# A change to a kernel

A Trainium2 kernel in Tile for eight cores. Each change is traced through the code before it is run; then its result is given, and at the end why.

## The inputs

From the reference program:

~~~python
kernel_name = 'mk_macaron_d1_jaxref_r8_382a0a'
~~~

The reference program's inputs, by name, type and shape, before any split over the cores:

~~~text
L0_attn_x: bfloat16 [1, 1024, 256]
L0_attn_Wq: bfloat16 [256, 256]
L0_attn_Wk: bfloat16 [256, 64]
L0_attn_Wv: bfloat16 [256, 64]
L0_attn_Wo: bfloat16 [256, 256]
L0_attn_bo: bfloat16 [256]
L0_ffn_router_weight: bfloat16 [8, 256]
L0_ffn_e_score_correction_bias: bfloat16 [8]
L0_ffn_gate_w: bfloat16 [8, 176, 256]
L0_ffn_up_w: bfloat16 [8, 176, 256]
L0_ffn_down_w: bfloat16 [8, 256, 176]
L0_ffn_shared_gate_w: bfloat16 [352, 256]
L0_ffn_shared_up_w: bfloat16 [352, 256]
L0_ffn_shared_down_w: bfloat16 [256, 352]
~~~

## The kernel

This version passes the check below.

~~~python
import concourse.bass as bass
from concourse import mybir
BF = mybir.dt.bfloat16
F32 = mybir.dt.float32
ACT = mybir.ActivationFunctionType
ALU = mybir.AluOpType
AX = mybir.AxisListType
G8 = [list(range(8))]
NEG = -1.0e30
CORES = ("core_a", "core_b", "hbm")
def input_shard_spec():
    return {
        "L0_attn_x": (None, CORES, None),
        "L0_ffn_gate_w": (CORES, None, None),
        "L0_ffn_up_w": (CORES, None, None),
        "L0_ffn_down_w": (CORES, None, None),
    }
def kernel(tc, ins, outs):
    nc = tc.nc
    out = outs[0][:]
    ins = {k: v[:] for k, v in ins.items()}
    gate_w, up_w, down_w = ins["L0_ffn_gate_w"], ins["L0_ffn_up_w"], ins["L0_ffn_down_w"]
    sgw, suw, sdw = ins["L0_ffn_shared_gate_w"], ins["L0_ffn_shared_up_w"], ins["L0_ffn_shared_down_w"]
    EN = mybir.EngineType
    with (
        tc.sbuf_pool(name="const", bufs=1) as cp,
        tc.sbuf_pool(name="work", bufs=2) as wp,
        tc.psum_pool(name="psR", bufs=4) as psR,
        tc.psum_pool(name="psT", bufs=2) as psT,
        tc.psum_pool(name="psY", bufs=2) as psY,
        tc.manual_schedule(),
    ):
        gn = cp.tile([128, 256], BF, name="gn")
        un = cp.tile([128, 256], BF, name="un")
        ln_ = cp.tile([96, 256], BF, name="lnat")
        dn = cp.tile([128, 2, 176], BF, name="dn")
        x = cp.tile([128, 256], BF, name="x")
        rwn = cp.tile([8, 256], BF, name="rwn")
        biasb = cp.tile([128, 8], BF, name="biasb")
        sgn = cp.tile([128, 2, 256], BF, name="sgn")
        sun = cp.tile([128, 2, 256], BF, name="sun")
        sgl = cp.tile([128, 256], BF, name="sgl")
        sul = cp.tile([128, 256], BF, name="sul")
        sdn = cp.tile([128, 2, 384], BF, name="sdn")
        wq = cp.tile([128, 2, 256], BF, name="wq")
        wk = cp.tile([128, 2, 64], BF, name="wk")
        wv = cp.tile([128, 2, 64], BF, name="wv")
        wo = cp.tile([128, 2, 256], BF, name="wo")
        bo = cp.tile([128, 256], BF, name="bo")
        nc.scalar.dma_start(out=x[:], in_=ins["L0_attn_x"][0])
        nc.sync.dma_start(out=gn[:], in_=gate_w[0, 0:128, :])
        nc.scalar.dma_start(out=un[:], in_=up_w[0, 0:128, :])
        nc.sync.dma_start(out=rwn[:], in_=ins["L0_ffn_router_weight"])
        nc.sync.dma_start(out=dn[:], in_=down_w[0].rearrange("(p j) i -> p j i", j=2))
        nc.scalar.dma_start(out=sun[:], in_=suw[0:256, :].rearrange("(p j) h -> p j h", j=2))
        nc.sync.dma_start(out=sgn[:], in_=sgw[0:256, :].rearrange("(p j) h -> p j h", j=2))
        nc.scalar.dma_start(out=sul[0:96, :], in_=suw[256:352, :])
        nc.sync.dma_start(out=sgl[0:96, :], in_=sgw[256:352, :])
        nc.sync.dma_start(out=ln_[0:48, :], in_=gate_w[0, 128:176, :])
        nc.sync.dma_start(out=ln_[48:96, :], in_=up_w[0, 128:176, :])
        nc.sync.dma_start(out=biasb[:], in_=ins["L0_ffn_e_score_correction_bias"].partition_broadcast(128))
        nc.sync.dma_start(out=sdn[:, :, 0:352], in_=sdw.rearrange("(p j) i -> p j i", j=2))
        nc.scalar.preload_act_table_set("natural_log_exp_and_others")
        def attention_loads():
            for t in (wq, wk, wv, wo, bo):
                nc.gpsimd.memset(t[0:1, 0:1] if len(t.shape) == 2 else t[0:1, 0, 0:1], 0.0)
            nc.sync.dma_start(out=wq[:], in_=ins["L0_attn_Wq"].rearrange("(k p) m -> p k m", p=128))
            nc.sync.dma_start(out=wk[:], in_=ins["L0_attn_Wk"].rearrange("(k p) m -> p k m", p=128))
            nc.sync.dma_start(out=wv[:], in_=ins["L0_attn_Wv"].rearrange("(k p) m -> p k m", p=128))
            nc.sync.dma_start(out=wo[:], in_=ins["L0_attn_Wo"].rearrange("(k p) m -> p k m", p=128))
            nc.sync.dma_start(out=bo[:], in_=ins["L0_attn_bo"].partition_broadcast(128))
        ident = cp.tile([128, 128], BF, name="ident")
        ownG = cp.tile([128, 2, 128], BF, name="ownG")
        ownU = cp.tile([128, 2, 128], BF, name="ownU")
        ownL = cp.tile([128, 16, 2, 2, 3], BF, name="ownL")
        ownD = cp.tile([128, 256], BF, name="ownD")
        ownE = cp.tile([16, 3, 256], BF, name="ownE")
        aG = cp.tile([128, 8, 2, 128], BF, name="aG")
        aU = cp.tile([128, 8, 2, 128], BF, name="aU")
        aL = cp.tile([128, 8, 16, 2, 2, 3], BF, name="aL")
        aD = cp.tile([128, 8, 256], BF, name="aD")
        aE = cp.tile([128, 3, 256], BF, name="aE")
        eps = cp.tile([128, 1], F32, name="eps")
        c256 = cp.tile([128, 128], BF, name="c256")
        ntri = cp.tile([128, 8, 8], F32, name="ntri")
        def ptile():
            return psT.tile([128, 8, 128], BF, name="pt", tag="pt")
        wqp = cp.tile([128, 2, 4, 4, 32], BF, name="wqp")
        wkv = cp.tile([128, 2, 4, 32], BF, name="wkv")
        va = cp.tile([128, 2, 4, 17], BF, name="va")
        mkq = cp.tile([128, 2, 128], BF, name="mkq")
        core0 = cp.tile([128, 8], F32, name="core0")
        negid = cp.tile([128, 128], BF, name="negid")
        ones = cp.tile([128, 1], BF, name="ones")
        x1 = cp.tile([128, 256], F32, name="x1")
        x1b = cp.tile([128, 256], F32, name="x1b")
        weights = tc.collective(replica_groups=G8, shared_outs=[aG[:], aU[:], aL[:], aD[:], aE[:]], sems=5)
        cc1 = weights.__enter__()
        nc.vector.memset(ident[:], 1.0)
        nc.gpsimd.affine_select(out=ident[:], in_=ident[:], compare_op=ALU.is_equal, fill=0.0, base=0, pattern=[[-1, 128]], channel_multiplier=1)
        nc.vector.memset(eps[:], 1e-5)
        nc.vector.memset(c256[:], 1.0 / 256)
        nc.vector.memset(ntri[:], -1e-36)
        nc.vector.memset(sgl[96:128, :], 0.0)
        nc.vector.memset(sul[96:128, :], 0.0)
        nc.vector.memset(sdn[:, :, 352:384], 0.0)
        nc.gpsimd.affine_select(out=ntri[:], in_=ntri[:], compare_op=ALU.is_gt, fill=0.0, base=0, pattern=[[1, 8], [-1, 8]], channel_multiplier=0)
        nc.vector.memset(mkq[:], 1.0)
        nc.vector.memset(core0[:], 0.0)
        nc.vector.memset(core0[:, 0:1], 1.0)
        nc.vector.memset(ones[:], 1.0)
        nc.vector.memset(va[:], 1.0)
        nc.gpsimd.affine_select(out=mkq[:, 0, :], in_=mkq[:, 0, :], compare_op=ALU.is_gt, fill=0.0, base=0, pattern=[[-1, 128]], channel_multiplier=1)
        nc.gpsimd.affine_select(out=mkq[:, 1, :], in_=mkq[:, 1, :], compare_op=ALU.is_ge, fill=0.0, base=0, pattern=[[1, 128]], channel_multiplier=-1)
        pid = nc.vector.partition_id()
        slot = (pid + 7) % 8
        def warm(n):
            warm_ps = psT.tile([128, 512], F32, name="warm", tag="pt")
            for _ in range(n):
                nc.tensor.matmul(warm_ps[:], lhsT=ident[:], rhs=ident[:].unsqueeze(1).to_broadcast([128, 4, 128]), start=True, stop=True)
        def own_in(nat, own):
            pt = ptile()
            for k in range(2):
                nc.tensor.transpose(pt[:, k, :], nat[:, 128 * k : 128 * k + 128], ident[:])
            nc.vector.tensor_copy(own[:], pt[:, 0:2, :])
        def raw_transposed():
            px = ptile()
            for k in range(2):
                nc.tensor.transpose(px[:, k, :], x[:, 128 * k : 128 * k + 128], ident[:])
            return px
        def own_left():
            pt = ptile()
            for k in range(2):
                nc.tensor.transpose(pt[:, k, 0:96], ln_[:, 128 * k : 128 * k + 128], ident[0:96, 0:96])
            for k in range(2):
                nc.vector.tensor_copy(ownL[:, :, k, :, :], pt[:, k, 0:96].rearrange("p (m c i) -> p i m c", m=2, c=3))
        def own_down():
            pt = ptile()
            for j in range(2):
                nc.tensor.transpose(pt[:, j, :], dn[:, j, 0:128], ident[:])
            nc.scalar.copy(ownD[:].rearrange("p (j f) -> p j f", j=2), pt[:, 0:2, :])
        def own_down_left():
            pt = ptile()
            for kk in range(3):
                for j in range(2):
                    nc.tensor.transpose(pt[0:16, 2 * kk + j, :], dn[:, j, 128 + 16 * kk : 144 + 16 * kk], ident[:])
            nc.scalar.copy(ownE[:].rearrange("p k (j f) -> p (k j) f", j=2), pt[0:16, 0:6, :])
        def send_weights():
            cc, s = cc1, cc1.sems
            sends = (
                (aG[:], ownG[:], "R p k f -> S p R k f"),
                (aU[:], ownU[:], "R p k f -> S p R k f"),
                (aL[:].rearrange("p r i k m c -> p r (i k m c)"), ownL[:].rearrange("p i k m c -> p (i k m c)"), "R p f -> S p R f"),
                (aD[:], ownD[:], "R p f -> S p R f"),
                (aE[:], ownE[:], "R p k f -> S (R p) k f"),
            )
            incs = [cc.remote_dma_broadcast_einops(o, i, remote_sem=s[n], repeat=e) for n, (o, i, e) in enumerate(sends)]
            for n, t in enumerate((aG, aU, aL, aD, aE)):
                cc.wait_inc(s[n], incs[n], acquire=[t[:]])
            weights.__exit__(None, None, None)
        def masks():
            nc.vector.tensor_scalar(negid[:], ident[:], NEG, None, op0=ALU.mult)
            nc.vector.tensor_scalar(mkq[:, 1, :], mkq[:, 1, :], core0[:, bass.ds(pid, 1)], None, op0=ALU.max)
        def rstd_of(src):
            st = wp.tile([128, 6], F32, name="st")
            mv = wp.tile([128, 2], F32, name="mv")
            ln = wp.tile([128, 1], F32, name="ln")
            rs = wp.tile([128, 1], F32, name="rs")
            nc.vector.bn_stats(st[:], src)
            nc.vector.bn_aggr(mv[:], st[:])
            nc.scalar.activation(ln[:], mv[:, 1:2], ACT.Ln, bias=eps[:])
            nc.scalar.activation(rs[:], ln[:], ACT.Exp, scale=-0.5)
            return mv, rs
        def transpose2(src, dst):
            n = src.shape[1] // 128
            pt = ptile()
            for k in range(n):
                nc.tensor.transpose(pt[:, k, :], src[:, 128 * k : 128 * k + 128], ident[:])
            nc.vector.tensor_copy(dst, pt[:, 0:n, :])
        nrw = cp.tile([128, 2, 8], F32, name="nrw")
        rT = cp.tile([128, 2, 8], BF, name="rT")
        bias32 = cp.tile([128, 8], F32, name="bias32")
        ident32 = cp.tile([128, 128], F32, name="ident32")
        def router_weights():
            pt = ptile()
            for k in range(2):
                nc.tensor.transpose(pt[:, k, 0:8], rwn[:, 128 * k : 128 * k + 128], ident[0:8, 0:8])
            nc.vector.tensor_copy(rT[:], pt[:, 0:2, 0:8])
            pl = psT.tile([128, 8], F32, name="pl", tag="pt")
            for k in range(2):
                nc.tensor.matmul(pl[:], lhsT=c256[:], rhs=rT[:, k, :], start=(k == 0), stop=(k == 1))
            nc.vector.tensor_tensor(nrw[:], pl[:].unsqueeze(1).to_broadcast([128, 2, 8]), rT[:], op=ALU.subtract)
        sgT = cp.tile([128, 2, 3, 128], BF, name="sgT")
        suT = cp.tile([128, 2, 3, 128], BF, name="suT")
        sdT = cp.tile([128, 3, 256], BF, name="sdT")
        def shared_in(m):
            nat, left, T, copy = ((sgn, sgl, sgT, nc.scalar.copy), (sun, sul, suT, nc.vector.tensor_copy))[m]
            pt = ptile()
            for k in range(2):
                for j in range(2):
                    nc.tensor.transpose(pt[:, 3 * k + j, :], nat[:, j, 128 * k : 128 * k + 128], ident[:])
                nc.tensor.transpose(pt[:, 3 * k + 2, :], left[:, 128 * k : 128 * k + 128], ident[:])
            copy(T[:].rearrange("p k c f -> p (k c) f"), pt[:, 0:6, :])
        def shared_down():
            pt = ptile()
            for j in range(2):
                for c in range(2):
                    nc.tensor.transpose(pt[:, 2 * c + j, :], sdn[:, j, c : 256 : 2], ident[:])
                nc.tensor.transpose(pt[:, 4 + j, :], sdn[:, j, 256:384], ident[:])
            nc.vector.tensor_copy(sdT[:].rearrange("p c (j f) -> p (c j) f", j=2), pt[:, 0:6, :])
        def wtile(m, k, c):
            if c < 8:
                return (aG, aU)[m][:, c, k, :]
            if c < 11:
                return aL[:, :, :, k, m, c - 8].rearrange("p r i -> p (r i)")
            return (sgT, suT)[m][:, k, c - 11, :]
        def dtile(c):
            if c < 8:
                return aD[:, c, :]
            if c < 11:
                return aE[:, c - 8, :]
            return sdT[:, c - 11, :]
        def ffn(src, dst, first):
            xT32 = wp.tile([128, 2, 128], F32, name="xT32")
            xh = wp.tile([128, 256], BF, name="xh")
            xT = wp.tile([128, 2, 128], BF, name="xT")
            ex = wp.tile([128, 8], F32, name="ex")
            if first:
                own_in(gn, ownG)
                router_weights()
                mv, rs = rstd_of(src)
                p32 = raw_transposed()
                nc.vector.tensor_copy(xT32[:], p32[:, 0:2, :])
                own_in(un, ownU)
            else:
                p32 = psT.tile([128, 2, 128], F32, name="p32", tag="pt")
                for k in range(2):
                    nc.tensor.transpose(p32[:, k, :], src[:, 128 * k : 128 * k + 128], ident32[:])
                mv, rs = rstd_of(src)
                nc.scalar.copy(xT32[:], p32[:])
                warm(1)
            nc.vector.tensor_scalar(xh[:], src, mv[:, 0:1], rs[:], op0=ALU.subtract, op1=ALU.mult)
            pl = psT.tile([128, 8], F32, name="pl", tag="pt")
            for k in range(2):
                nc.tensor.matmul(pl[:], lhsT=xT32[:, k, :], rhs=nrw[:, k, :], start=(k == 0), stop=(k == 1))
            if first:
                own_down()
            nc.scalar.activation(ex[:], pl[:], ACT.Exp, scale=rs[:])
            transpose2(xh[:], xT[:])
            if first:
                own_left()
                shared_in(0)
                own_down_left()
                shared_in(1)
                nc.scalar.preload_act_table(ACT.Silu)
                send_weights()
                nc.vector.tensor_copy(bias32[:], biasb[:])
            else:
                nc.scalar.preload_act_table(ACT.Silu)
            groups = ((11, 3), (0, 4), (4, 4), (8, 3))
            pg, pu, hs = {}, {}, {}
            def project(m, gi):
                c0, n = groups[gi]
                p = psR.tile([128, 4, 128], F32, name="pp", tag="r")
                (pg, pu)[m][gi] = p
                for c in range(c0, c0 + n):
                    for k in range(2):
                        nc.tensor.matmul(p[:, c - c0, :], lhsT=wtile(m, k, c), rhs=xT[:, k, :], start=(k == 0), stop=(k == 1))
            sgs, us = {}, {}
            def silu(gi):
                c0, n = groups[gi]
                sgs[gi] = wp.tile([128, 4, 128], BF, name="sg%d" % gi)
                nc.scalar.activation(sgs[gi][:, 0:n, :], pg[gi][:, 0:n, :], ACT.Silu)
            def up_copy(gi):
                c0, n = groups[gi]
                us[gi] = wp.tile([128, 4, 128], BF, name="us%d" % gi)
                nc.scalar.copy(us[gi][:, 0:n, :], pu[gi][:, 0:n, :])
            def gated(gi):
                c0, n = groups[gi]
                hs[gi] = wp.tile([128, 4, 128], BF, name="h%d" % c0)
                nc.vector.tensor_tensor(hs[gi][:, 0:n, :], sgs[gi][:, 0:n, :], us.get(gi, pu[gi])[:, 0:n, :], op=ALU.mult)
            def weighted(gi):
                c0, n = groups[gi]
                w = cwb[:, c0 : c0 + n, :] if c0 < 8 else cwb[:, 8:9, :].to_broadcast([128, 3, 128])
                nc.vector.tensor_tensor(hs[gi][:, 0:n, :], hs[gi][:, 0:n, :], w, op=ALU.mult)
            def down(gi):
                c0, n = groups[gi]
                y, a, b = (ysr[:, 0, :], 11, 13) if gi == 0 else (ysr[:, 1, :], 0, 10)
                for c in range(c0, c0 + n):
                    nc.tensor.matmul(y, lhsT=hs[gi][:, c - c0, :], rhs=dtile(c), start=(c == a), stop=(c == b))
            order = ((0, 0), (1, 0), (0, 1), (0, 2), (1, 1), (1, 2)) if first else ((0, 0), (1, 0), (0, 1), (1, 1), (0, 2), (1, 2))
            for m, gi in order:
                project(m, gi)
            project(0, 3)
            project(1, 3)
            silu(0)
            up_copy(0)
            silu(1)
            up_copy(1)
            silu(2)
            silu(3)
            sc = wp.tile([128, 8], F32, name="sc")
            nc.vector.tensor_scalar(ex[:], ex[:], 1.0, None, op0=ALU.add)
            nc.vector.reciprocal(sc[:], ex[:])
            sf = wp.tile([128, 8], F32, name="sf")
            nc.vector.tensor_tensor(sf[:], sc[:], bias32[:], op=ALU.add)
            gs = wp.tile([128, 4], F32, name="gs")
            nc.vector.tensor_tensor(gs[:], sf[:, 0:8:2], sf[:, 1:8:2], op=ALU.add)
            def rank(v, n):
                df = wp.tile([128, n, n], F32, name="df%d" % n)
                rk = wp.tile([128, n], F32, name="rk%d" % n)
                nc.vector.tensor_tensor(df[:], v.unsqueeze(1).to_broadcast([128, n, n]), v.unsqueeze(2).to_broadcast([128, n, n]), op=ALU.subtract)
                nc.vector.tensor_tensor(df[:], df[:], ntri[:, 0:n, 0:n], op=ALU.is_gt)
                nc.vector.tensor_reduce(rk[:], df[:], axis=AX.X, op=ALU.add)
                return rk
            r4 = rank(gs[:], 4)
            ms = wp.tile([128, 8], F32, name="ms")
            nc.vector.scalar_tensor_tensor(ms[:].rearrange("p (g b) -> p g b", b=2), r4[:].unsqueeze(2).to_broadcast([128, 4, 2]), 2.0, sf[:].rearrange("p (g b) -> p g b", b=2), op0=ALU.is_lt, op1=ALU.mult)
            r8 = rank(ms[:], 8)
            wx = wp.tile([128, 8, 16], BF, name="wx")
            nc.vector.scalar_tensor_tensor(wx[:], r8[:].unsqueeze(2).to_broadcast([128, 8, 16]), 2.0, sc[:].unsqueeze(2).to_broadcast([128, 8, 16]), op0=ALU.is_lt, op1=ALU.mult)
            if first:
                shared_down()
                masks()
            gated(0)
            gated(1)
            cwb = wp.tile([128, 9, 128], BF, name="cwb")
            for c0, n in ((0, 4), (4, 4), (8, 1)):
                pc = psT.tile([128, n, 128], F32, name="pc", tag="pt")
                for c in range(c0, c0 + n):
                    l = wx[:, c, 0:1].to_broadcast([128, 128]) if c < 8 else wx[:].rearrange("p e i -> p (e i)")
                    nc.tensor.matmul(pc[:, c - c0, :], lhsT=l, rhs=ident[:], start=True, stop=True)
                nc.scalar.copy(cwb[:, c0 : c0 + n, :], pc[:])
            w0 = wp.tile([128, 8], F32, name="w0")
            ws = wp.tile([128, 1], F32, name="ws")
            wr = wp.tile([128, 1], F32, name="wr")
            ysr = psY.tile([128, 2, 256], F32, name="ysr", tag="y")
            xs = wp.tile([128, 256], F32, name="xs")
            gated(2)
            nc.vector.scalar_tensor_tensor(w0[:], r8[:], 2.0, sc[:], op0=ALU.is_lt, op1=ALU.mult)
            weighted(1)
            down(0)
            nc.vector.tensor_reduce(ws[:], w0[:], axis=AX.X, op=ALU.add)
            weighted(2)
            nc.vector.tensor_scalar(ws[:], ws[:], 1e-20, 0.8, op0=ALU.add, op1=ALU.mult)
            down(1)
            gated(3)
            nc.vector.reciprocal(wr[:], ws[:])
            weighted(3)
            down(2)
            down(3)
            v = lambda t: t.rearrange("t (j p) -> t j p", j=2)
            nc.vector.scalar_tensor_tensor(v(xs[:]), v(ysr[:, 0, :]), 0.5, src.rearrange("t (p j) -> t j p", j=2), op0=ALU.mult, op1=ALU.add)
            nc.vector.scalar_tensor_tensor(dst.rearrange("t (p j) -> t j p", j=2), v(ysr[:, 1, :]), wr[:], v(xs[:]), op0=ALU.mult, op1=ALU.add)
        def attention_constants():
            nc.gpsimd.memset(wqp[:], 0.0)
            attention_loads()
            nc.gpsimd.tensor_copy(ident32[:], ident[:])
            for k in range(2):
                nc.gpsimd.tensor_scalar(wqp[:, k, :, :, 0:16], wq[:, k, :].rearrange("p (g r d) -> p r g d", g=4, r=4), 0.25, None, op0=ALU.mult)
            nc.gpsimd.tensor_copy(wkv[:, :, :, 0:16], wk[:].rearrange("p k (g d) -> p k g d", g=4))
            nc.gpsimd.tensor_copy(wkv[:, :, :, 16:32], wv[:].rearrange("p k (g d) -> p k g d", g=4))
        ffn(x[:], x1[:], True)
        attention_constants()
        nc.scalar.preload_act_table_set("natural_log_exp_and_others")
        banks = [[]]
        def masked_bank(b, g):
            ps = psR.tile([128, 4, 128], F32, name="ps", tag="r")
            banks[b].append(ps)
            nc.tensor.matmul(ps[:].rearrange("p a f -> p (a f)"), lhsT=negid[:], rhs=mkq[:, b, :].unsqueeze(1).to_broadcast([128, 4, 128]), start=True, stop=False)
        xa = cp.tile([128, 256], BF, name="xa")
        mv, rs = rstd_of(x1[:])
        nc.vector.tensor_scalar(xa[:], x1[:], mv[:, 0:1], rs[:], op0=ALU.subtract, op1=ALU.mult)
        nc.vector.tensor_tensor(x1b[:], x1[:], bo[:], op=ALU.add)
        for g in range(4):
            masked_bank(0, g)
        warm(2)
        xaT = cp.tile([128, 2, 128], BF, name="xaT")
        transpose2(xa[:], xaT[:])
        kv = cp.tile([128, 128], BF, name="kv")
        kvo = cp.tile([128, 128], BF, name="kvo")
        every = cp.tile([128, 8, 128], BF, name="every")
        pk = psT.tile([128, 128], F32, name="pk", tag="pt")
        for k in range(2):
            nc.tensor.matmul(pk[:], lhsT=wkv[:, k, :, :].rearrange("p g d -> p (g d)"), rhs=xaT[:, k, :], start=(k == 0), stop=(k == 1))
        nc.vector.tensor_copy(kvo[:], pk[:])
        with tc.collective(replica_groups=G8, shared_outs=[every[:]], sems=1) as cc:
            (recv,) = cc.sems
            inc = cc.remote_dma_broadcast_einops(every[:], kvo[:], remote_sem=recv, repeat="R p f -> S p R f")
            cc.wait_inc(recv, inc, acquire=[every[:]])
        pq = psT.tile([128, 4, 128], F32, name="pq", tag="pt")
        qT = cp.tile([128, 4, 128], BF, name="qT")
        for r in range(4):
            for k in range(2):
                nc.tensor.matmul(pq[:, r, :], lhsT=wqp[:, k, r, :, :].rearrange("p g d -> p (g d)"), rhs=xaT[:, k, :], start=(k == 0), stop=(k == 1))
        nc.scalar.copy(qT[:, 0:2, :], pq[:, 0:2, :])
        nc.vector.tensor_copy(qT[:, 2:4, :], pq[:, 2:4, :])
        warm(2)
        po = [psY.tile([128, 8, 17], F32, name="po", tag="y") for _ in range(2)]
        pT = cp.tile([128, 2, 4, 4, 128], BF, name="pT")
        def score(b, g):
            o = 32 * g
            nc.tensor.matmul(banks[b][g][:].rearrange("p a f -> p (a f)"), lhsT=(kvo, kv)[b][o : o + 32, :], rhs=qT[o : o + 32, :, :].rearrange("p r f -> p (r f)"), start=False, stop=True, tile_position=(o, 0))
        def weight(b, g):
            nc.scalar.activation(pT[:, b, g, :, :], banks[b][g][:], ACT.Exp)
        def value_rows(b):
            pt = ptile()
            nc.tensor.transpose(pt[:, 0, :], (kvo, kv)[b][:], ident[:])
            nc.vector.tensor_copy(va[:, b, :, 0:16], pt[:, 0, :].rearrange("p (g d) -> p g d", g=4)[:, :, 16:32])
        def values(b, g):
            for r in range(4):
                nc.tensor.matmul(po[g // 2][:, 4 * (g % 2) + r, :], lhsT=pT[:, b, g, r, :], rhs=va[:, b, g, :], start=(b + g % 2 + r == 0), stop=(b + g % 2 + r == 5))
        for g in range(4):
            score(0, g)
        for g in range(4):
            weight(0, g)
        value_rows(0)
        warm(3)
        nc.vector.tensor_copy(kv[:], every[:, bass.ds(slot, 1), :].rearrange("p a f -> p (a f)"))
        banks.append([])
        for g in range(4):
            masked_bank(1, g)
            score(1, g)
            weight(1, g)
        value_rows(1)
        for g in range(4):
            values(0, g)
        rden = cp.tile([128, 16], F32, name="rden")
        at = cp.tile([128, 256], BF, name="at")
        atT = cp.tile([128, 2, 128], BF, name="atT")
        x2 = cp.tile([128, 256], F32, name="x2")
        def normalise(po, hf):
            a = slice(8 * hf, 8 * hf + 8)
            nc.vector.reciprocal(rden[:, a], po[:, :, 16])
            nc.vector.tensor_tensor(at[:, 128 * hf : 128 * hf + 128].rearrange("p (h d) -> p h d", h=8), po[:, :, 0:16], rden[:, a].unsqueeze(2).to_broadcast([128, 8, 16]), op=ALU.mult)
        def project_out(pw, hf):
            pt = ptile()
            nc.tensor.transpose(pt[:, 0, :], at[:, 128 * hf : 128 * hf + 128], ident[:])
            nc.vector.tensor_copy(atT[:, hf, :], pt[:, 0, :])
            nc.tensor.matmul(pw[:], lhsT=atT[:, hf, :], rhs=wo[:, hf, :], start=(hf == 0), stop=(hf == 1))
        rng = cp.tile([128, 16], F32, name="rng")
        far = cp.tile([128, 1], F32, name="far")
        safe = cp.tile([128, 1], BF, name="safe")
        cnt = cp.tile([1, 1], mybir.dt.int32, name="cnt")
        pw = psT.tile([128, 256], F32, name="pw", tag="pt")
        values(1, 0)
        values(1, 1)
        normalise(po[0], 0)
        nc.vector.tensor_tensor(rng[:, 0:8], rden[:, 0:8], po[0][:, :, 16], op=ALU.max)
        warm(1)
        values(1, 2)
        project_out(pw, 0)
        values(1, 3)
        normalise(po[1], 1)
        nc.vector.tensor_tensor(rng[:, 8:16], rden[:, 8:16], po[1][:, :, 16], op=ALU.max)
        nc.vector.tensor_reduce(far[:], rng[:], axis=AX.X, op=ALU.max)
        warm(2)
        pt = ptile()
        nc.tensor.transpose(pt[:, 0, :], at[:, 128:256], ident[:])
        nc.vector.tensor_scalar(safe[:], far[:], 1e25, None, op0=ALU.is_lt)
        nc.vector.tensor_copy(atT[:, 1, :], pt[:, 0, :])
        pc = psT.tile([1, 1], F32, name="pc", tag="pt")
        nc.tensor.matmul(pc[:], lhsT=safe[:], rhs=ones[:], start=True, stop=True)
        nc.tensor.matmul(pw[:], lhsT=atT[:, 1, :], rhs=wo[:, 1, :], start=False, stop=True)
        nc.scalar.copy(cnt[:], pc[:])
        nc.vector.tensor_tensor(x2[:], pw[:], x1b[:], op=ALU.add)
        warm(1)
        nsafe = nc.values_load(cnt[0:1, 0:1], min_val=0, max_val=128, skip_runtime_bounds_check_because="a count of 128 partitions")
        with tc.If(nsafe != 128, preferred_fallthrough_block=False):
            pf = psY.tile([128, 16, 17], F32, name="pf", tag="y")
            for hp in range(8):
                g, r0 = hp // 2, 2 * (hp % 2)
                o = 32 * g
                ps = psR.tile([128, 2, 2, 128], F32, name="pf2", tag="r")
                for b in range(2):
                    nc.tensor.matmul(ps[:, :, b, :], lhsT=mkq[:, b, :], rhs=negid[:].unsqueeze(1).to_broadcast([128, 2, 128]), start=(b == 0), stop=False)
                for b in range(2):
                    ks = (kvo, kv)[b][o : o + 32, :]
                    for a in range(2):
                        nc.tensor.matmul(ps[:, a, b, :], lhsT=qT[o : o + 32, r0 + a, :], rhs=ks, start=False, stop=(a + b == 2), tile_position=(o, 0))
                nm = wp.tile([128, 2], F32, name="nm")
                nc.vector.tensor_reduce(nm[:], ps[:].rearrange("p a b f -> p a (b f)"), axis=AX.X, op=ALU.max)
                nc.vector.tensor_scalar(nm[:], nm[:], -1.0, None, op0=ALU.mult)
                pe = wp.tile([128, 2, 2, 128], BF, name="pe")
                for a in range(2):
                    nc.scalar.activation(pe[:, a, :, :], ps[:, a, :, :], ACT.Exp, bias=nm[:, a : a + 1])
                pt = ptile()
                for a in range(2):
                    for b in range(2):
                        nc.tensor.transpose(pt[:, 2 * a + b, :], pe[:, a, b, :], ident[:])
                pet = wp.tile([128, 4, 128], BF, name="pet")
                nc.vector.tensor_copy(pet[:], pt[:, 0:4, :])
                for a in range(2):
                    for b in range(2):
                        nc.tensor.matmul(pf[:, 4 * g + r0 + a, :], lhsT=pet[:, 2 * a + b, :], rhs=va[:, b, g, :], start=(b == 0), stop=(b == 1))
            pw = psT.tile([128, 256], F32, name="pw2", tag="pt")
            for hf in range(2):
                normalise(pf[:, 8 * hf : 8 * hf + 8, :], hf)
                project_out(pw, hf)
            nc.vector.tensor_tensor(x2[:], pw[:], x1b[:], op=ALU.add)
        x3 = cp.tile([128, 256], BF, name="x3")
        ffn(x2[:], x3[:], False)
        allx = cp.tile([128, 8, 256], BF, name="allx")
        with tc.collective(replica_groups=G8, shared_outs=[allx[:]], sems=2) as cc:
            for i in range(2):
                a = slice(64 * i, 64 * i + 64)
                inc = cc.remote_dma_broadcast_einops(allx[a], x3[a, :], remote_sem=cc.sems[i], repeat="R p f -> S p R f")
                cc.wait_inc(cc.sems[i], inc, acquire=[allx[a]])
        o = out[0].rearrange("(r p) f -> p r f", p=128)
        nc.sync.dma_start(out=o[0:64], in_=allx[0:64])
        nc.scalar.dma_start(out=o[64:128], in_=allx[64:128])
~~~

## The check

Each version is built for the chip and then run in the instruction-level simulator with its race detector on. The run must end, and the outputs must be finite and agree with the reference within bounds. A version can fail by a data race, a semaphore race, a deadlock, NaN or inf, wrong values, a read of memory that it has not written, or a refusal by the build. The simulator fills memory that was never written with NaN and refuses most reads of bytes that still belong to an earlier tile. Tile gives a tile its slot at its first write; tiles of one tag take their slots in the order in which the code first writes them, while other ready work may be reordered; a deadlock over slots is found when the kernel is built.

## Change 1, to the kernel above

~~~diff
--- before.py
+++ after.py
@@ -83,8 +83,8 @@
         eps = cp.tile([128, 1], F32, name="eps")
         c256 = cp.tile([128, 128], BF, name="c256")
         ntri = cp.tile([128, 8, 8], F32, name="ntri")
-        def ptile():
-            return psT.tile([128, 8, 128], BF, name="pt", tag="pt")
+        def ptile(y=False):
+            return (psY if y else psT).tile([128, 8, 128], BF, name="pt", tag="y" if y else "pt")
         wqp = cp.tile([128, 2, 4, 4, 32], BF, name="wqp")
         wkv = cp.tile([128, 2, 4, 32], BF, name="wkv")
         va = cp.tile([128, 2, 4, 17], BF, name="va")
@@ -114,17 +114,17 @@
         nc.gpsimd.affine_select(out=mkq[:, 1, :], in_=mkq[:, 1, :], compare_op=ALU.is_ge, fill=0.0, base=0, pattern=[[1, 128]], channel_multiplier=-1)
         pid = nc.vector.partition_id()
         slot = (pid + 7) % 8
-        def warm(n):
-            warm_ps = psT.tile([128, 512], F32, name="warm", tag="pt")
+        def warm(n, cols=512, pool=None):
+            warm_ps = (pool or psT).tile([128, cols], F32, name="warm", tag="r" if pool is psR else "pt")
             for _ in range(n):
-                nc.tensor.matmul(warm_ps[:], lhsT=ident[:], rhs=ident[:].unsqueeze(1).to_broadcast([128, 4, 128]), start=True, stop=True)
+                nc.tensor.matmul(warm_ps[:], lhsT=ident[:], rhs=ident[:].unsqueeze(1).to_broadcast([128, cols // 128, 128]), start=True, stop=True)
         def own_in(nat, own):
             pt = ptile()
             for k in range(2):
                 nc.tensor.transpose(pt[:, k, :], nat[:, 128 * k : 128 * k + 128], ident[:])
             nc.vector.tensor_copy(own[:], pt[:, 0:2, :])
         def raw_transposed():
-            px = ptile()
+            px = ptile(True)
             for k in range(2):
                 nc.tensor.transpose(px[:, k, :], x[:, 128 * k : 128 * k + 128], ident[:])
             return px
@@ -140,24 +140,27 @@
                 nc.tensor.transpose(pt[:, j, :], dn[:, j, 0:128], ident[:])
             nc.scalar.copy(ownD[:].rearrange("p (j f) -> p j f", j=2), pt[:, 0:2, :])
         def own_down_left():
-            pt = ptile()
+            pt = ptile(True)
             for kk in range(3):
                 for j in range(2):
                     nc.tensor.transpose(pt[0:16, 2 * kk + j, :], dn[:, j, 128 + 16 * kk : 144 + 16 * kk], ident[:])
             nc.scalar.copy(ownE[:].rearrange("p k (j f) -> p (k j) f", j=2), pt[0:16, 0:6, :])
-        def send_weights():
-            cc, s = cc1, cc1.sems
-            sends = (
-                (aG[:], ownG[:], "R p k f -> S p R k f"),
-                (aU[:], ownU[:], "R p k f -> S p R k f"),
-                (aL[:].rearrange("p r i k m c -> p r (i k m c)"), ownL[:].rearrange("p i k m c -> p (i k m c)"), "R p f -> S p R f"),
-                (aD[:], ownD[:], "R p f -> S p R f"),
-                (aE[:], ownE[:], "R p k f -> S (R p) k f"),
-            )
-            incs = [cc.remote_dma_broadcast_einops(o, i, remote_sem=s[n], repeat=e) for n, (o, i, e) in enumerate(sends)]
-            for n, t in enumerate((aG, aU, aL, aD, aE)):
-                cc.wait_inc(s[n], incs[n], acquire=[t[:]])
-            weights.__exit__(None, None, None)
+        def send_weights(names):
+            s = cc1.sems
+            sends = {
+                "G": (aG, aG[:], ownG[:], "R p k f -> S p R k f"),
+                "U": (aU, aU[:], ownU[:], "R p k f -> S p R k f"),
+                "L": (aL, aL[:].rearrange("p r i k m c -> p r (i k m c)"), ownL[:].rearrange("p i k m c -> p (i k m c)"), "R p f -> S p R f"),
+                "D": (aD, aD[:], ownD[:], "R p f -> S p R f"),
+                "E": (aE, aE[:], ownE[:], "R p k f -> S (R p) k f"),
+            }
+            for n in names:
+                t, o, i, e = sends[n]
+                sem = s["GULDE".index(n)]
+                inc = cc1.remote_dma_broadcast_einops(o, i, remote_sem=sem, repeat=e)
+                cc1.wait_inc(sem, inc, acquire=[t[:]])
+            if "E" in names:
+                weights.__exit__(None, None, None)
         def masks():
             nc.vector.tensor_scalar(negid[:], ident[:], NEG, None, op0=ALU.mult)
             nc.vector.tensor_scalar(mkq[:, 1, :], mkq[:, 1, :], core0[:, bass.ds(pid, 1)], None, op0=ALU.max)
@@ -200,7 +203,7 @@
                 for j in range(2):
                     nc.tensor.transpose(pt[:, 3 * k + j, :], nat[:, j, 128 * k : 128 * k + 128], ident[:])
                 nc.tensor.transpose(pt[:, 3 * k + 2, :], left[:, 128 * k : 128 * k + 128], ident[:])
-            copy(T[:].rearrange("p k c f -> p (k c) f"), pt[:, 0:6, :])
+            return lambda: copy(T[:].rearrange("p k c f -> p (k c) f"), pt[:, 0:6, :])
         def shared_down():
             pt = ptile()
             for j in range(2):
@@ -225,38 +228,8 @@
             xh = wp.tile([128, 256], BF, name="xh")
             xT = wp.tile([128, 2, 128], BF, name="xT")
             ex = wp.tile([128, 8], F32, name="ex")
-            if first:
-                own_in(gn, ownG)
-                router_weights()
-                mv, rs = rstd_of(src)
-                p32 = raw_transposed()
-                nc.vector.tensor_copy(xT32[:], p32[:, 0:2, :])
-                own_in(un, ownU)
-            else:
-                p32 = psT.tile([128, 2, 128], F32, name="p32", tag="pt")
-                for k in range(2):
-                    nc.tensor.transpose(p32[:, k, :], src[:, 128 * k : 128 * k + 128], ident32[:])
-                mv, rs = rstd_of(src)
-                nc.scalar.copy(xT32[:], p32[:])
-                warm(1)
-            nc.vector.tensor_scalar(xh[:], src, mv[:, 0:1], rs[:], op0=ALU.subtract, op1=ALU.mult)
-            pl = psT.tile([128, 8], F32, name="pl", tag="pt")
-            for k in range(2):
-                nc.tensor.matmul(pl[:], lhsT=xT32[:, k, :], rhs=nrw[:, k, :], start=(k == 0), stop=(k == 1))
-            if first:
-                own_down()
-            nc.scalar.activation(ex[:], pl[:], ACT.Exp, scale=rs[:])
-            transpose2(xh[:], xT[:])
-            if first:
-                own_left()
-                shared_in(0)
-                own_down_left()
-                shared_in(1)
-                nc.scalar.preload_act_table(ACT.Silu)
-                send_weights()
-                nc.vector.tensor_copy(bias32[:], biasb[:])
-            else:
-                nc.scalar.preload_act_table(ACT.Silu)
+            def stats():
+                return rstd_of(src)
             groups = ((11, 3), (0, 4), (4, 4), (8, 3))
             pg, pu, hs = {}, {}, {}
             def project(m, gi):
@@ -288,24 +261,19 @@
                 y, a, b = (ysr[:, 0, :], 11, 13) if gi == 0 else (ysr[:, 1, :], 0, 10)
                 for c in range(c0, c0 + n):
                     nc.tensor.matmul(y, lhsT=hs[gi][:, c - c0, :], rhs=dtile(c), start=(c == a), stop=(c == b))
-            order = ((0, 0), (1, 0), (0, 1), (0, 2), (1, 1), (1, 2)) if first else ((0, 0), (1, 0), (0, 1), (1, 1), (0, 2), (1, 2))
-            for m, gi in order:
-                project(m, gi)
-            project(0, 3)
-            project(1, 3)
-            silu(0)
-            up_copy(0)
-            silu(1)
-            up_copy(1)
-            silu(2)
-            silu(3)
-            sc = wp.tile([128, 8], F32, name="sc")
-            nc.vector.tensor_scalar(ex[:], ex[:], 1.0, None, op0=ALU.add)
-            nc.vector.reciprocal(sc[:], ex[:])
-            sf = wp.tile([128, 8], F32, name="sf")
-            nc.vector.tensor_tensor(sf[:], sc[:], bias32[:], op=ALU.add)
-            gs = wp.tile([128, 4], F32, name="gs")
-            nc.vector.tensor_tensor(gs[:], sf[:, 0:8:2], sf[:, 1:8:2], op=ALU.add)
+            w0 = wp.tile([128, 8], F32, name="w0")
+            ws = wp.tile([128, 1], F32, name="ws")
+            wr = wp.tile([128, 1], F32, name="wr")
+            xs = wp.tile([128, 256], F32, name="xs")
+            cwb = wp.tile([128, 9, 128], BF, name="cwb")
+            def normalised():
+                nc.vector.tensor_scalar(xh[:], src, mv[:, 0:1], rs[:], op0=ALU.subtract, op1=ALU.mult)
+            def logits():
+                pl = psT.tile([128, 8], F32, name="pl", tag="pt")
+                for k in range(2):
+                    nc.tensor.matmul(pl[:], lhsT=xT32[:, k, :], rhs=nrw[:, k, :], start=(k == 0), stop=(k == 1))
+                nc.scalar.activation(ex[:], pl[:], ACT.Exp, scale=rs[:])
+                nc.scalar.preload_act_table(ACT.Silu)
             def rank(v, n):
                 df = wp.tile([128, n, n], F32, name="df%d" % n)
                 rk = wp.tile([128, n], F32, name="rk%d" % n)
@@ -313,43 +281,140 @@
                 nc.vector.tensor_tensor(df[:], df[:], ntri[:, 0:n, 0:n], op=ALU.is_gt)
                 nc.vector.tensor_reduce(rk[:], df[:], axis=AX.X, op=ALU.add)
                 return rk
-            r4 = rank(gs[:], 4)
-            ms = wp.tile([128, 8], F32, name="ms")
-            nc.vector.scalar_tensor_tensor(ms[:].rearrange("p (g b) -> p g b", b=2), r4[:].unsqueeze(2).to_broadcast([128, 4, 2]), 2.0, sf[:].rearrange("p (g b) -> p g b", b=2), op0=ALU.is_lt, op1=ALU.mult)
-            r8 = rank(ms[:], 8)
-            wx = wp.tile([128, 8, 16], BF, name="wx")
-            nc.vector.scalar_tensor_tensor(wx[:], r8[:].unsqueeze(2).to_broadcast([128, 8, 16]), 2.0, sc[:].unsqueeze(2).to_broadcast([128, 8, 16]), op0=ALU.is_lt, op1=ALU.mult)
+            r = {}
+            def route_groups():
+                sc = wp.tile([128, 8], F32, name="sc")
+                nc.vector.tensor_scalar(ex[:], ex[:], 1.0, None, op0=ALU.add)
+                nc.vector.reciprocal(sc[:], ex[:])
+                sf = wp.tile([128, 8], F32, name="sf")
+                nc.vector.tensor_tensor(sf[:], sc[:], bias32[:], op=ALU.add)
+                gs = wp.tile([128, 4], F32, name="gs")
+                nc.vector.tensor_tensor(gs[:], sf[:, 0:8:2], sf[:, 1:8:2], op=ALU.add)
+                r4 = rank(gs[:], 4)
+                ms = wp.tile([128, 8], F32, name="ms")
+                nc.vector.scalar_tensor_tensor(ms[:].rearrange("p (g b) -> p g b", b=2), r4[:].unsqueeze(2).to_broadcast([128, 4, 2]), 2.0, sf[:].rearrange("p (g b) -> p g b", b=2), op0=ALU.is_lt, op1=ALU.mult)
+                r.update(sc=sc, ms=ms)
+            def route_experts():
+                sc, ms = r["sc"], r["ms"]
+                r8 = rank(ms[:], 8)
+                wx = wp.tile([128, 8, 16], BF, name="wx")
+                nc.vector.scalar_tensor_tensor(wx[:], r8[:].unsqueeze(2).to_broadcast([128, 8, 16]), 2.0, sc[:].unsqueeze(2).to_broadcast([128, 8, 16]), op0=ALU.is_lt, op1=ALU.mult)
+                r.update(r8=r8, wx=wx)
+            def expert_weights(parts):
+                wx = r["wx"]
+                for c0, n in parts:
+                    pc = psT.tile([128, n, 128], F32, name="pc", tag="pt")
+                    for c in range(c0, c0 + n):
+                        l = wx[:, c, 0:1].to_broadcast([128, 128]) if c < 8 else wx[:].rearrange("p e i -> p (e i)")
+                        nc.tensor.matmul(pc[:, c - c0, :], lhsT=l, rhs=ident[:], start=True, stop=True)
+                    nc.scalar.copy(cwb[:, c0 : c0 + n, :], pc[:])
+            def weight_sum(i):
+                if i == 0:
+                    nc.vector.scalar_tensor_tensor(w0[:], r["r8"][:], 2.0, r["sc"][:], op0=ALU.is_lt, op1=ALU.mult)
+                elif i == 1:
+                    nc.vector.tensor_reduce(ws[:], w0[:], axis=AX.X, op=ALU.add)
+                elif i == 2:
+                    nc.vector.tensor_scalar(ws[:], ws[:], 1e-20, 0.8, op0=ALU.add, op1=ALU.mult)
+                else:
+                    nc.vector.reciprocal(wr[:], ws[:])
+            v = lambda t: t.rearrange("t (j p) -> t j p", j=2)
             if first:
+                warm(6, 128, psR)
+                own_in(gn, ownG)
+                router_weights()
+                p32 = raw_transposed()
+                mv, rs = stats()
+                nc.vector.tensor_copy(xT32[:], p32[:, 0:2, :])
+                warm(3, 128, psR)
+                own_in(un, ownU)
+                send_weights("GU")
+                warm(3, 128, psR)
+                own_down()
+                normalised()
+                logits()
+                transpose2(xh[:], xT[:])
+                project(0, 1)
+                project(0, 2)
+                silu(1)
+                silu(2)
+                nc.vector.tensor_copy(bias32[:], biasb[:])
+                route_groups()
+                own_left()
+                copy_gate = shared_in(0)
+                copy_gate()
+                own_down_left()
+                project(0, 0)
+                silu(0)
+                copy_up = shared_in(1)
+                copy_up()
+                send_weights("LDE")
+                project(1, 1)
+                project(1, 0)
+                project(1, 2)
+                route_experts()
                 shared_down()
+                expert_weights(((0, 4), (4, 4)))
+                project(0, 3)
+                project(1, 3)
+                silu(3)
+                expert_weights(((8, 1),))
+                ysr = psY.tile([128, 2, 256], F32, name="ysr", tag="y")
+                gated(1)
+                gated(0)
+                gated(2)
+                weight_sum(0)
+                weighted(1)
+                weight_sum(1)
+                weighted(2)
+                weight_sum(2)
+                down(0)
+                gated(3)
+                weight_sum(3)
+                weighted(3)
                 masks()
-            gated(0)
-            gated(1)
-            cwb = wp.tile([128, 9, 128], BF, name="cwb")
-            for c0, n in ((0, 4), (4, 4), (8, 1)):
-                pc = psT.tile([128, n, 128], F32, name="pc", tag="pt")
-                for c in range(c0, c0 + n):
-                    l = wx[:, c, 0:1].to_broadcast([128, 128]) if c < 8 else wx[:].rearrange("p e i -> p (e i)")
-                    nc.tensor.matmul(pc[:, c - c0, :], lhsT=l, rhs=ident[:], start=True, stop=True)
-                nc.scalar.copy(cwb[:, c0 : c0 + n, :], pc[:])
-            w0 = wp.tile([128, 8], F32, name="w0")
-            ws = wp.tile([128, 1], F32, name="ws")
-            wr = wp.tile([128, 1], F32, name="wr")
-            ysr = psY.tile([128, 2, 256], F32, name="ysr", tag="y")
-            xs = wp.tile([128, 256], F32, name="xs")
-            gated(2)
-            nc.vector.scalar_tensor_tensor(w0[:], r8[:], 2.0, sc[:], op0=ALU.is_lt, op1=ALU.mult)
-            weighted(1)
-            down(0)
-            nc.vector.tensor_reduce(ws[:], w0[:], axis=AX.X, op=ALU.add)
-            weighted(2)
-            nc.vector.tensor_scalar(ws[:], ws[:], 1e-20, 0.8, op0=ALU.add, op1=ALU.mult)
-            down(1)
-            gated(3)
-            nc.vector.reciprocal(wr[:], ws[:])
-            weighted(3)
-            down(2)
-            down(3)
-            v = lambda t: t.rearrange("t (j p) -> t j p", j=2)
+                down(1)
+                down(2)
+                down(3)
+            else:
+                p32 = psT.tile([128, 2, 128], F32, name="p32", tag="pt")
+                for k in range(2):
+                    nc.tensor.transpose(p32[:, k, :], src[:, 128 * k : 128 * k + 128], ident32[:])
+                mv, rs = stats()
+                nc.scalar.copy(xT32[:], p32[:])
+                warm(2)
+                normalised()
+                logits()
+                transpose2(xh[:], xT[:])
+                for gi in (0, 1, 2):
+                    project(0, gi)
+                    project(1, gi)
+                project(0, 3)
+                project(1, 3)
+                silu(0)
+                up_copy(0)
+                silu(1)
+                up_copy(1)
+                silu(2)
+                silu(3)
+                route_groups()
+                route_experts()
+                expert_weights(((0, 4), (4, 4), (8, 1)))
+                gated(0)
+                gated(1)
+                gated(2)
+                weight_sum(0)
+                weighted(1)
+                weight_sum(1)
+                ysr = psY.tile([128, 2, 256], F32, name="ysr", tag="y")
+                down(0)
+                gated(3)
+                weight_sum(2)
+                weighted(2)
+                weight_sum(3)
+                weighted(3)
+                down(1)
+                down(2)
+                down(3)
             nc.vector.scalar_tensor_tensor(v(xs[:]), v(ysr[:, 0, :]), 0.5, src.rearrange("t (p j) -> t j p", j=2), op0=ALU.mult, op1=ALU.add)
             nc.vector.scalar_tensor_tensor(dst.rearrange("t (p j) -> t j p", j=2), v(ysr[:, 1, :]), wr[:], v(xs[:]), op0=ALU.mult, op1=ALU.add)
         def attention_constants():
@@ -418,10 +483,14 @@
         warm(3)
         nc.vector.tensor_copy(kv[:], every[:, bass.ds(slot, 1), :].rearrange("p a f -> p (a f)"))
         banks.append([])
-        for g in range(4):
+        for g in (0, 2):
             masked_bank(1, g)
+            masked_bank(1, g + 1)
             score(1, g)
+            score(1, g + 1)
             weight(1, g)
+            weight(1, g + 1)
+            warm(1)
         value_rows(1)
         for g in range(4):
             values(0, g)
~~~

### Trace

1. Hunks in order.
- `ptile(y)` can draw from `psY`, tag "y".
- `warm` gains `cols` and `pool`, with tag "r" for `psR`.
- `raw_transposed` and `own_down_left` move to tag "y".
- `send_weights(names)` is split, using five semaphores indexed by `"GULDE".index(n)`; the exit happens on "E".
- `shared_in` returns its copy as a lambda.
- `ffn` becomes helper closures with a separate schedule for `first` and for the second pass.
- `w0`, `ws`, `wr`, `xs`, `cwb` are declared earlier; `masks()` moves later.
- The first pass has no `up_copy`.
- Scores of the second key block go in pairs, each pair followed by `warm(1)`.

2. Shapes in `warm(6, 128, psR)`. The output is [128,128] F32, 512 bytes per partition. The moving operand is `ident[:].unsqueeze(1).to_broadcast([128, 1, 128])`, 128 columns, against 4x128 for 512 before. The output was already 2-D beside a 3-D operand. `ident` is written by the memset and `affine_select` before any warm. Sizes agree.

3. PSUM space. Tag "y" takes [128,8,128] BF, 2048 bytes, the same as `ysr` at 2x256x4. Tag "r" keeps 4x128x4 = 2048. Banks are 4+2+2 = 8, unchanged.

4. Does tag "r" (4 slots) deadlock in the first pass? First writes in order: warm A, B, C, pg1, pg2, pg0, pu1, pu0, pu2, pg3, pu3.
- The warms have no reader and end with their matmuls. pg1 takes the fourth slot, pg2 follows A, pg0 follows B, pu1 follows C.
- pu0 needs pg1 gone: `silu(1)`, already written. pu2 needs pg2 gone: `silu(2)`. pg3 needs pg0 gone: `silu(0)`, whose `sgT` operand came through `copy_gate()` earlier.
- At pu3 the slots hold pu1, pu0, pu2, pg3. Their readers `silu(3)` and `gated(1)` stand later in the code than `project(1, 3)`.

5. Is pu3 then a cycle? `silu(3)` on ScalarE follows the `cwb` copies of (0,4) and (4,4), whose matmuls stand before `project(0, 3)` on TensorE. `gated(1)` on VectorE follows `shared_down`'s copy and `route_experts`, also fed by earlier TensorE work; its `sg1` and pu1 exist. Nothing before either reader needs work after `project(1, 3)`. A release written later on another engine is also what the earlier version needed: its fifth projection waited for `silu(0)`, written after all eight. The chain drains.

6. Tag "pt" (2 slots) in the first pass: gn, router transposes, router pl, un, dn, logits pl, xh, left, shared gate, shared up, shared down, then three pc.
- `own_left` waits for the logits `Exp`.
- The shared gate waits for the xh copy.
- Shared up waits for the `ownL` copies, which follow `route_groups` on VectorE; that needs only `ex`, `bias32` and `ntri`.
- Shared down waits for `copy_gate`. The first pc waits for `copy_up`; the second for the `sdT` copy; the third for a `cwb` copy.

Every release hangs on earlier TensorE output.

7. Tag "y": px, the down-left tile, `ysr`, two `po`. `ysr` needs px released, which is `nc.vector.tensor_copy(xT32[:], p32[:, 0:2, :])`. The first `po` needs the `ownE` copy, and the second needs the two last VectorE reads of `ysr`. Those come long before `values(0, 0)`. The `ysr` of the second pass follows the `po` or `pf` reads as before.

8. Collective. "GU" uses indices 0 and 1; "LDE" uses 2, 3, 4, so no semaphore is counted twice. `weights.__exit__` runs once, since only "LDE" contains "E". `own_in(gn, ownG)` and `own_in(un, ownU)` precede the first call; `own_down`, `own_left` and `own_down_left` precede the second.

9. Can send-then-wait hang across cores? The wait for G depends only on each core's G send, which needs `ownG`. U then follows. L needs `ownL`; VectorE reaches that after `route_groups`. `ownE`'s ScalarE copy follows `silu(1)` and `silu(2)`, which need aG from the peers, but no peer's G send depends on anybody's E. Every core runs the same order, so each stage completes. The final collective has the same send, wait, send, wait form inside one context.

10. Reading `aG` before the exit is new: `project(0, 1)` stands between the two send calls. What orders it? `cc1.wait_inc(sem, inc, acquire=[t[:]])` names `aG` and has been written by then. `project(1, 1)` reads `aU` after its own acquire; `project(0, 3)` reads `aL` after "LDE"; `dtile` reads `aD` and `aE` later still. The body of the collective's exit is not printed, so whether it forbids an early reader cannot be read here.

11. Names and first reads. `mv, rs` are assigned in `ffn` before `normalised()` and `logits()` run. `r` receives `sc, ms` before `route_experts`, and `r8, wx` before `expert_weights` and `weight_sum(0)`. `bias32` is copied before `route_groups`. `ysr` is bound before `down(0)` in both branches. `wr` is written by `weight_sum(3)` before the closing op. `weighted(3)` reads `cwb[:, 8:9, :]` after the (8,1) part. In the second pass, `weighted(1)` and `weighted(2)` follow all three parts and their `gated` calls.

12. Is `gated` legal without `up_copy`? `us.get(gi, pu[gi])` gives PSUM for every group in the first pass. The other operand `sgs` is SBUF BF, and the Trainium skill's PSUM page allows one PSUM tensor input to a VectorE instruction. Groups 2 and 3 already did this.

13. Accumulation in `ysr`: both halves share one bank. `down(0)` runs c=11,12,13 and ends before `down(1)` starts with c=0 and clears the bits of the bank; group 0 needs no further adding, and its data stays, as the PSUM page of the Trainium skill says of `first_mm`. The order `down(1)`, `down(2)`, `down(3)` reaches c=10 with stop. Values hold.

14. Activation tables. `logits` issues Exp and then the Silu preload, and every `silu` follows. `own_down` and its copy precede. Before attention, the set with ln and exp is preloaded again. No Silu runs under the wrong set.

15. `masks()` now follows `weighted(3)`. Readers of `negid` and the altered `mkq[:, 1, :]` are `masked_bank` calls after `ffn`, so writes still come first.

16. Paired scores: g=0 appends banks 0 and 1, then scores them; g=2 appends 2 and 3. Indices match `banks[1][g]`. Slots come from `weight(0, g)`, all written earlier. `warm(1)` takes a "pt" slot without a reader, and `value_rows(1)` follows. Each bank keeps start in the mask and stop in its score.

17. Second pass, tag "r": pg2 needs `silu(0)`, pu2 `up_copy(0)`, pg3 `silu(1)`, pu3 `up_copy(1)`, all in ScalarE order with inputs from earlier projections. This chain drains too.

18. Weighing: no fault found. The riskiest new access is the TensorE read of `aG` while the collective is still open; the `acquire=[t[:]]` wait before it closes it. The second risk is pu3's slot, closed by `silu(3)` or `gated(1)`, neither of which depends on it. The forecast is a pass.

Verdict before the run: it passes the check (chance of passing: 82 in 100).

### Result

The version passed the check.

## Why change 1 passed

A near version read memory that it had not written, or went out of bounds:

~~~text
concourse.bass_interp.WorkerFailure: Worker process crashed during simulation: 1 (exit code 1), 2 (exit code 1), 3 (exit code 1), 4 (exit code 1), 5 (exit code 1), 6 (exit code 1), 7 (exit code 1), 8 (exit code 1)
Worker 1 raised RuntimeError: Attempt to read data for sbuf tensor aG_148 (id: 29) accessed memory that's uninitialized
(The other workers' errors are in this exception's `raised`, and on stderr.)
~~~

From that version to this one:

~~~diff
--- before.py
+++ after.py
@@ -146,17 +146,20 @@
                     nc.tensor.transpose(pt[0:16, 2 * kk + j, :], dn[:, j, 128 + 16 * kk : 144 + 16 * kk], ident[:])
             nc.scalar.copy(ownE[:].rearrange("p k (j f) -> p (k j) f", j=2), pt[0:16, 0:6, :])
-        def send_weights():
-            cc, s = cc1, cc1.sems
-            sends = (
-                (aG[:], ownG[:], "R p k f -> S p R k f"),
-                (aU[:], ownU[:], "R p k f -> S p R k f"),
-                (aL[:].rearrange("p r i k m c -> p r (i k m c)"), ownL[:].rearrange("p i k m c -> p (i k m c)"), "R p f -> S p R f"),
-                (aD[:], ownD[:], "R p f -> S p R f"),
-                (aE[:], ownE[:], "R p k f -> S (R p) k f"),
-            )
-            incs = [cc.remote_dma_broadcast_einops(o, i, remote_sem=s[n], repeat=e) for n, (o, i, e) in enumerate(sends)]
-            for n, t in enumerate((aG, aU, aL, aD, aE)):
-                cc.wait_inc(s[n], incs[n], acquire=[t[:]])
-            weights.__exit__(None, None, None)
+        def send_weights(names):
+            s = cc1.sems
+            sends = {
+                "G": (aG, aG[:], ownG[:], "R p k f -> S p R k f"),
+                "U": (aU, aU[:], ownU[:], "R p k f -> S p R k f"),
+                "L": (aL, aL[:].rearrange("p r i k m c -> p r (i k m c)"), ownL[:].rearrange("p i k m c -> p (i k m c)"), "R p f -> S p R f"),
+                "D": (aD, aD[:], ownD[:], "R p f -> S p R f"),
+                "E": (aE, aE[:], ownE[:], "R p k f -> S (R p) k f"),
+            }
+            for n in names:
+                t, o, i, e = sends[n]
+                sem = s["GULDE".index(n)]
+                inc = cc1.remote_dma_broadcast_einops(o, i, remote_sem=sem, repeat=e)
+                cc1.wait_inc(sem, inc, acquire=[t[:]])
+            if "E" in names:
+                weights.__exit__(None, None, None)
         def masks():
             nc.vector.tensor_scalar(negid[:], ident[:], NEG, None, op0=ALU.mult)
@@ -325,4 +328,5 @@
                 warm(3, 128, psR)
                 own_in(un, ownU)
+                send_weights("GU")
                 warm(3, 128, psR)
                 own_down()
@@ -344,5 +348,5 @@
                 copy_up = shared_in(1)
                 copy_up()
-                send_weights()
+                send_weights("LDE")
                 project(1, 1)
                 project(1, 0)
~~~

The change moves the first reads of `aG` ahead of most of the weight exchange: `project(0, 1)` and `project(0, 2)` now stand before `own_left`, `own_down_left` and the "LDE" sends. What keeps this right is `send_weights("GU")`, placed directly after `own_in(un, ownU)`. It issues the `aG` and `aU` broadcasts and declares `cc1.wait_inc(sem, inc, acquire=[t[:]])` for each. That call stalls no engine; it makes this core's later reads of `aG` wait for the full count on its semaphore, so the projections' matmuls read it only after all peers' pushes have landed.

The near version had one `send_weights()` after `copy_up()`, hence after `project(0, 1)`, `project(0, 2)` and `project(0, 0)`. In program order nothing had then written `aG`, and no acquire yet covered it. Its message, "sbuf tensor aG_148 ... accessed memory that's uninitialized", names that buffer; the reader is likely a matmul of `project(0, 1)`, through `wtile`'s `(aG, aU)[m][:, c, k, :]`. The other buffers are also read in time: `project(1, 1)` reads `aU` after its acquire, and `aL`, `aD` and `aE` are first read after `send_weights("LDE")`.

On a chip. No chip run of this version is shown, and a pass in the simulator leaves that open.

The trace in hindsight. Step 10 decided it: `aG` is read before the exit, ordered by its acquire. Step 4 is false in "whose `sgT` operand": `silu(0)` reads pg0, and `sgT` is an operand of the matmuls of `project(0, 0)`; the slot count stands. Step 9 is false where "U then follows" makes U's send a stage behind the wait for G: `wait_inc` holds no engine, so U's send waits for no G count; the absence of a hang stands. Step 15 is false in naming only `masked_bank` calls as readers: the mask matmuls inside `tc.If` also read `negid` and `mkq`, but they too stand after the first `ffn`. The result settles step 10's doubt about the unprinted exit, as far as the simulator shows.

To carry over. When readers of a collective's output are moved earlier, check that both the send and the `wait_inc` whose `acquire=` names that buffer are written before the first read, buffer by buffer.
